# A change to a kernel

A Trainium2 kernel in raw Bass. Each change is traced through the code before it is run; then its result is given, and at the end why.

## The inputs

The reference program's inputs, by name, type and shape:

~~~text
L0_attn_x: float32 [2, 1024, 256]
L0_attn_wq: float32 [256, 256]
L0_attn_wk: float32 [256, 256]
L0_attn_wv: float32 [256, 256]
L0_attn_wo: float32 [256, 256]
L0_attn_fq1_w: float32 [16, 16]
L0_attn_fq1_b: float32 [16]
L0_attn_fq2_w: float32 [16, 16]
L0_attn_fq2_b: float32 [16]
L0_attn_fk1_w: float32 [16, 16]
L0_attn_fk1_b: float32 [16]
L0_attn_fk2_w: float32 [16, 16]
L0_attn_fk2_b: float32 [16]
L0_attn_norm_w: float32 [16]
L0_ffn_ln1_w: float32 [256]
L0_ffn_wq: float32 [256, 2048]
L0_ffn_wk: float32 [256, 512]
L0_ffn_wv: float32 [256, 512]
L0_ffn_wo: float32 [2048, 256]
L0_ffn_ln2_w: float32 [256]
L0_ffn_gate_w: float32 [256, 8]
L0_ffn_w1: float32 [8, 256, 1024]
L0_ffn_w2: float32 [8, 1024, 256]
L0_ffn_w3: float32 [8, 256, 1024]
~~~

## The kernel

This version passes the check below. Parts that the changes do not touch are left out, as marked.

~~~python
from contextlib import ExitStack
import concourse.bass as bass
from concourse import mybir
F32 = mybir.dt.float32
F32R = mybir.dt.float32r
BF16 = mybir.dt.bfloat16
U32 = mybir.dt.uint32
ALU = mybir.AluOpType
ACT = mybir.ActivationFunctionType
AX = mybir.AxisListType
P = 128
D = 256
KB = D // P
BATCH, SEQ = 2, 1024
NT = BATCH * SEQ // P
# ... lines 16 to 18 left out
NH, NKV, DH = 32, 8, 64
G = NH // NKV
E, F = 8, 1024
FB = F // P
TOPK = 2
UR = 3
FIRST = 9
FULL, MIXED = 24, 3
NS = FIRST + FULL + MIXED
UNIT = P // 2
LOADS = FULL + 2 * MIXED
RUN = LOADS // UR
FOUND = FULL + 3 * MIXED
PLAN = ["F"] * 7 + (["M"] + ["F"] * 6) * 2 + ["M"] + ["F"] * 5
AGAIN = 4
SETTLED = NS - AGAIN
# ... lines 35 to 42 left out
ROWS = 4
# ... lines 44 to 46 left out
STEP_ITEM = ["H0", "H1", "H2", "V2", "F0", "F1", "F2", "V1"]
def item_of(t):
    n, ct = divmod(t, TB)
    kind, i = STEP_ITEM[ct]
# ... lines 51 to 70 left out
def expert_slots():
    slots, fulls, load, mixed = [((x,), x % UR * (FIRST // UR) + x // UR) for x in range(FIRST)], [0] * UR, FIRST, 0
    for kind in PLAN:
# ... lines 74 to 82 left out
SLOTS = expert_slots()
UNIT_OF_LOAD = {x - FIRST: 2 * (column - FIRST) + side for loads, column in SLOTS[FIRST:] for side, x in enumerate(loads)}
UNIT_RUNS = sum(i < UR or UNIT_OF_LOAD[i] != UNIT_OF_LOAD[i - UR] + 2 for i in range(LOADS))
ADDED = [0]
# ... lines 87 to 90 left out
def build(nc, a, out):
    ctx = ExitStack()
    with ctx:
        def sb(name, shape, dt=F32):
            return ctx.enter_context(nc.sbuf_tensor(name, shape, dt))
# ... lines 96 to 113 left out
        def S(name):
            if name not in sems:
                sems[name] = ctx.enter_context(nc.semaphore(name))
            return sems[name]
        bank = [ctx.enter_context(nc.psum_tensor(f"bank{i}", [P, 512], F32)) for i in range(4)]
        wide = ctx.enter_context(nc.psum_tensor("wide", [P, 4, 512], F32))
        x_all = sb("x_all", [P, NT, D])
        acc = sb("acc", [P, NT, D])
# ... lines 122 to 194 left out
        vt = sb("vt", [P, 2, TB, DH])
# ... lines 196 to 236 left out
        full = sb("full", [P, 2, E, NT])
# ... lines 238 to 251 left out
        prod = sb("prod", [P, TOPK, BATCH, E, TB])
# ... lines 253 to 258 left out
        slotei = sb("slotei", [1, FIRST + LOADS], mybir.dt.int32)
# ... lines 260 to 262 left out
        freshi = sb("freshi", [1, FIRST + LOADS], mybir.dt.int32)
        hundreds = sb("hundreds", [P, 2, NT])
        unitno = sb("unitno", [1, FIRST + LOADS])
        restart = sb("restart", [P, E, TB])
        C = TOPK * NT
# ... lines 268 to 279 left out
        torow = sb("torow", [P, NS + MIXED], U32)
# ... lines 281 to 285 left out
        tileno = sb("tileno", [P, NT], BF16)
        token1 = sb("token1", [P, 1])
        nowhere = sb("nowhere", [P, 1])
        relu = [spare[:, i * 4 * P:(i + 1) * 4 * P] for i in range(2)]
        gated = spare[:, 8 * P:(8 + FB) * P].rearrange("p (f c) -> p f c", f=FB)
        xs_sb = [spare[:, (16 + KB * u) * P:(16 + KB * (u + 1)) * P] for u in range(UR)]
# ... lines 292 to 297 stand in the diff
            def sb_early(name, shape, dt):
                return early.enter_context(nc.sbuf_tensor(name, shape, dt))
            khi = sb_early("khi", [P, 3 * HALF], F32R)
            klo = sb_early("klo", [P, 3 * HALF], F32R)
            qhl = sb_early("qhl", [P, G, 3 * HALF], F32R)
        gturn = sb("gturn", [P, FB, P])
# ... lines 304 to 308 left out
        wpart = sb("wpart", [P, FOUND])
        shifted = sb("shifted", [P, MIXED])
        wshifted = sb("wshifted", [P, MIXED])
        passed = sb("passed", [1, LOADS, 2 * E])
# ... lines 313 to 318 stand in the diff
        last_rstd = sb("last_rstd", [P, AGAIN])
        y_sb = [sb(f"y_sb{u}", [P, D]) for u in range(UR)]
        first_hT = spare[:, 0:KB * TB * P].rearrange("p (k n) -> p k n", k=KB)
        first_places = wq_g[:].rearrange("p i k n -> p (i k n)").bitcast(BF16).rearrange("p (c x) -> p c x", c=TOPK * TB)
# ... lines 323 to 329 left out
        def _(sp):
            for n, w in enumerate(("wq", "wk", "wv", "wo")):
                sp.dma_start(wnat[:, n], a[f"L0_attn_{w}"].rearrange("(k p) d -> p k d", p=P)).then_inc(S("wnat_loaded"), 16)
            for t, w in ((ln1, "ln1_w"), (ln2, "ln2_w")):
                for k in range(KB):
                    sp.dma_start(t[:, k:k + 1], a[f"L0_ffn_{w}"][k * P:(k + 1) * P].rearrange("(e o) -> e o", o=1)).then_inc(S("ln_loaded"), 16)
            sp.dma_start(gate[:], a["L0_ffn_gate_w"].rearrange("(k p) e -> p k e", p=P)).then_inc(S("ln_loaded"), 16)
# ... lines 337 to 340 left out
            def load_group(g):
                sp.dma_start(wq_g[:, g % 2], wq_v[:, :, g * (G * DH):(g + 1) * (G * DH)]).then_inc(S(f"w_loaded{g % 2}"), 16)
                sp.dma_start(wkv_g[:, g % 2, :, 0:DH], wk_v[:, :, g * DH:(g + 1) * DH]).then_inc(S(f"w_loaded{g % 2}"), 16)
                sp.dma_start(wkv_g[:, g % 2, :, DH:2 * DH], wv_v[:, :, g * DH:(g + 1) * DH]).then_inc(S(f"w_loaded{g % 2}"), 16)
            load_group(0)
            load_group(1)
            sp.wait_ge(S("ao_psum"), TB)
            for u in range(2):
                for g in range(NKV):
# ... lines 350 to 355 stand in the diff
            w1_v = a["L0_ffn_w1"].rearrange("e (k p) f -> p e k f", p=P)
            w3_v = a["L0_ffn_w3"].rearrange("e (k p) f -> p e k f", p=P)
            w2_v = a["L0_ffn_w2"].rearrange("e (f p) d -> p e f d", p=P)
            h_v = hbuf[0:NT * P].rearrange("(t p) d -> p t d", p=P)
            t_v = tbuf.rearrange("(t p) d -> p t d", p=P)
            sp.wait_ge(S("acc_done"), BATCH * NKV * TB - TB)
            sp.dma_start(h_v[:, 0:TB], acc[:, 0:TB]).then_inc(S("h_stored"), 16)
            def store_rows(i):
                sp.wait_ge(S("t_ready"), i + 1)
                rows = rT_all[:, i % 2, i // 2 * SEQ:(i // 2 + 1) * SEQ].rearrange("p (t c) -> p t c", t=4)
                sp.dma_start(t_v[:, i * 4:(i + 1) * 4], rows).then_inc(S("t_stored"), 16)
            def load_w1(u, e, fresh):
                sp.dma_start(w1_e[u], w1_v[:, bass.ds(e, 1)].rearrange("p o k f -> p (o k) f"), cond=fresh != 0).then_inc(S(f"w1_loaded{u}"), 16)
            def load_w3(u, e, fresh):
                sp.dma_start(w3_e[u], w3_v[:, bass.ds(e, 1)].rearrange("p o k f -> p (o k) f"), cond=fresh != 0).then_inc(S(f"w3_loaded{u}"), 16)
            def load_w2(u, e, fresh):
                sp.dma_start(w2_e[u], w2_v[:, bass.ds(e, 1)].rearrange("p o f d -> p (o f) d"), cond=fresh != 0).then_inc(S(f"w2_loaded{u}"), 16)
            store_rows(0)
            store_rows(1)
            sp.wait_ge(S("slots_known"), 1)
            for load in range(FIRST):
                u = load % UR
                slot = u * (FIRST // UR) + load // UR
                e = sp.value_load(slotei[0:1, slot:slot + 1], min_val=0, max_val=E - 1)
                fresh = sp.value_load(freshi[0:1, slot:slot + 1], min_val=0, max_val=1)
                if load == 0:
                    sp.wait_ge(S("pT_psum"), blocks_before(TILES - 1))
                if load == 2:
                    sp.wait_ge(S("o2_psum"), TILES)
                if load >= UR:
                    sp.wait_ge(S(f"load_used{u}"), load // UR)
                load_w1(u, e, fresh)
                if load == 1:
                    sp.wait_ge(S("o2_psum"), TILES - 1)
                load_w3(u, e, fresh)
                if load == 0:
                    sp.wait_ge(S("pT_psum"), blocks_before(TILES))
                load_w2(u, e, fresh)
                if load == 2:
                    sp.wait_ge(S("acc_done"), BATCH * NKV * TB)
                    sp.dma_start(h_v[:, TB:NT], acc[:, TB:NT]).then_inc(S("h_stored"), 16)
                if load == 7:
# ... lines 398 to 404 stand in the diff
                    e = sp.value_load(slotei[0:1, bass.ds(slot, 1)], min_val=0, max_val=E - 1)
                    fresh = sp.value_load(freshi[0:1, bass.ds(slot, 1)], min_val=0, max_val=1)
# ... lines 407 to 415 stand in the diff
        def _(gp):
            nc.gpsimd.memset(ident[:], 0.0).then_inc(S("constants_ready"), 1)
            nc.gpsimd.memset(tri[:], 1.0).then_inc(S("constants_ready"), 1)
# ... lines 419 to 423 left out
            nc.gpsimd.iota(hundreds[:, 0], [[P, NT]], base=0, channel_multiplier=0,
                           allow_small_or_imprecise_dtypes=True).then_inc(S("constants_ready"), 1)
            nc.gpsimd.iota(hundreds[:, 1], [[P, NT]], base=UNIT, channel_multiplier=0,
# ... lines 427 to 431 left out
            nc.gpsimd.iota(tileno[:], [[1, NT]], base=0, channel_multiplier=0,
                           allow_small_or_imprecise_dtypes=True).then_inc(S("constants_ready"), 1)
            nc.gpsimd.iota(token1[:], [[0, 1]], base=1, channel_multiplier=1,
                           allow_small_or_imprecise_dtypes=True).then_inc(S("constants_ready"), 1)
            nc.gpsimd.iota(nowhere[:], [[0, 1]], base=NT * P + 1, channel_multiplier=1,
                           allow_small_or_imprecise_dtypes=True).then_inc(S("constants_ready"), 1)
# ... lines 438 to 443 stand in the diff
                                    pattern=[[-1, P]], channel_multiplier=1).then_inc(S("constants_ready"), 1)
            nc.gpsimd.affine_select(out=tri[:], in_=tri[:], compare_op=ALU.is_ge, fill=0.0, base=0,
                                    pattern=[[1, P]], channel_multiplier=-1).then_inc(S("constants_ready"), 1)
# ... lines 447 to 450 left out
            nc.gpsimd.memset(starts[:, FIRST:FIRST + LOADS:RUN], 1.0).then_inc(S("constants_ready"), 1)
            gp.wait_ge(S("constants_ready"), 23)
            nc.gpsimd.affine_select(out=headmask[:], in_=headmask[:], compare_op=ALU.is_ge, fill=0.0, base=DK - 1,
                                    pattern=[[DK, HB]], channel_multiplier=-1).then_inc(S("constants_ready"), 1)
            nc.gpsimd.tensor_copy(rep[:], ident[0:DK, 0:DK].rearrange("p (o e) -> p o e", o=1).to_broadcast([DK, HB, DK])).then_inc(S("constants_ready"), 1)
            nc.gpsimd.memset(vp[:], 0.0).then_inc(S("constants_ready"), 1)
            nc.gpsimd.memset(state[:], 0.0).then_inc(S("constants_ready"), 1)
            gp.wait_ge(S("constants_ready"), NCONST - 3)
            nc.gpsimd.tensor_scalar(bd[:], headmask[:].rearrange("p (h o) -> p h o", o=1).to_broadcast([P, HB, DK]), 1.0 / DK, None, ALU.mult).then_inc(S("constants_ready"), 1)
            nc.gpsimd.tensor_tensor(rowpairs[:], headmask[:, 0:2 * HR], headmask[:, 2 * HR:4 * HR], ALU.add).then_inc(S("constants_ready"), 1)
            gp.wait_ge(S("constants_ready"), NCONST - 1)
# ... lines 462 to 464 left out
            for u in range(UR):
                at = 0
                while at < RUN:
                    first = UNIT_OF_LOAD[at * UR + u]
                    run = 1
                    while at + run < RUN and UNIT_OF_LOAD[(at + run) * UR + u] == first + 2 * run:
                        run += 1
                    nc.gpsimd.iota(unitno[:, FIRST + u * RUN + at:FIRST + u * RUN + at + run], [[2, run]], base=first, channel_multiplier=0,
                                   allow_small_or_imprecise_dtypes=True).then_inc(S("constants_ready"), 1)
                    at += run
            def power(i, n, dst, src, asked, given):
                gp.wait_ge(S(asked), i + 1)
                nc.gpsimd.tensor_tensor(dst, src, neghalf[:].to_broadcast([P, n]), ALU.pow).then_inc(S(given), 1)
            def x_power(part):
                gp.wait_ge(S("ve_x"), part + 1)
                dst = x_part(hrstd, part)
                nc.gpsimd.tensor_tensor(dst, x_part(hve, part), neghalf[:].rearrange("p (o t) -> p o t", o=1).to_broadcast(dst.shape), ALU.pow).then_inc(S("rstd_x"), 1)
            x_power(0)
            def pair_step(s):
                front, mid, back = s < TB, 1 <= s <= TB, 2 <= s <= TB + 1
                if back:
                    power(s - 2, BATCH, rstds["ao"], ves["ao"], "ve_ao", "rstd_ao")
                    gp.wait_ge(S("aon_ready"), s - 1)
                    xb = x_pairs(x_all, s - 2)
                    nc.gpsimd.tensor_tensor(xb, xb, aon, ALU.add).then_inc(S("x1_ready"), 1)
                if mid and s < TB:
                    gp.wait_ge(S("o_psum"), s)
                    gp.wait_ge(S("kvt_ready"), s)
                    nc.gpsimd.tensor_tensor(state, state, kvt, ALU.add).then_inc(S("state_ready"), 1)
                if front:
                    gp.wait_ge(S("qT_ready"), s + 1)
                    if s:
                        gp.wait_ge(S("scores1"), 2 * s - 1)
                    nc.gpsimd.tensor_tensor(qx[:, 0].rearrange("p b h c -> p h b c"), qT[:, 0].rearrange("p (o b) c -> p o b c", o=1).to_broadcast([P, HR, BATCH, P]),
                                            rowmask[:].rearrange("p (h o q) -> p h o q", o=1, q=1).to_broadcast([P, HR, BATCH, P]), ALU.mult).then_inc(S("qx0_ready"), 1)
# ... lines 500 to 504 left out
            def double(n, half):
                i = n * 2 + half
                cols = slice(place_in_half(n, half), place_in_half(n, half) + HALF)
                gp.wait_ge(S("khi_ready"), i + 1)
                if i:
                    gp.wait_ge(S("k_doubled"), i)
                nc.gpsimd.tensor_copy(khi[DH:P, cols], khi[0:DH, cols]).then_inc(S("khi_doubled"), 1)
                gp.wait_ge(S("khi_doubled"), i + 1)
                gp.wait_ge(S("klo_ready"), i + 1)
                nc.gpsimd.tensor_copy(klo[DH:P, cols], klo[0:DH, cols]).then_inc(S("k_doubled"), 1)
            for s in range(TB + 2):
                pair_step(s)
                if s == TB - 1:
                    gp.wait_ge(S("v_psum"), TB)
                    nc.gpsimd.memset(causal, 0.0).then_inc(S("causal_ready"), 1)
                    gp.wait_ge(S("causal_ready"), 1)
                    nc.gpsimd.affine_select(out=causal[:, SEQ - P:SEQ], in_=causal[:, SEQ - P:SEQ], compare_op=ALU.is_ge, fill=MASKED, base=0,
                                            pattern=[[-1, P]], channel_multiplier=1).then_inc(S("causal_ready"), 1)
                if s == TB:
                    gp.wait_ge(S("rstd_y"), TB - 1)
                    double(0, 0)
                    gp.wait_ge(S("k_doubled"), 1)
# ... lines 527 to 530 left out
            gp.wait_ge(S("k_doubled"), 2 * NSEQ)
            power(0, TB, hrstd[:, 0:TB], hve[:, 0:TB], "ve_h", "rstd_h")
            def gather(e):
                u, slot = e % UR, SLOTS[e][1]
# ... lines 535 to 546 stand in the diff
                gather(e)
            gp.wait_ge(S("rows_ready"), 2)
            gp.wait_ge(S("h_stored"), 32)
            for e in range(NS):
                u = e % UR
                parts, slot = SLOTS[e]
                if e == 2:
                    power(1, TB, hrstd[:, TB:NT], hve[:, TB:NT], "ve_h", "rstd_h")
                if e + UR == FIRST:
                    gp.wait_ge(S("t_stored"), 16 * 4)
                    gp.wait_ge(S("rows_ready"), 3)
                if e + UR < NS:
                    gp.wait_ge(S("sT_psum"), e + 1)
                    gather(e + UR)
                if e == FIRST:
                    gp.wait_ge(S("rows_ready"), 4)
# ... lines 563 to 583 stand in the diff
                    if e:
                        gp.wait_ge(S("added"), ADDED[e] + 16 * side)
                    nc.gpsimd.indirect_dma_start(out=hbuf, out_offset=bass.IndirectOffsetOnAxis(ap=torow[:, column:column + 1], axis=0),
                                                 in_=y_sb[u][:], in_offset=None, compute_op=ALU.add).then_inc(S("added"), 16)
            gp.wait_ge(S("stored"), 16 * (NT // 2))
            for i in range(AGAIN):
                column = SLOTS[SETTLED + i][1]
                gp.wait_ge(S("final_ready"), i + 1)
                if i:
                    gp.wait_ge(S("final_stored"), 16 * i)
                nc.gpsimd.indirect_dma_start(out=out.rearrange("b s d -> (b s) d"), out_offset=bass.IndirectOffsetOnAxis(ap=torow[:, column:column + 1], axis=0),
                                             in_=hrow[i][:], in_offset=None, bounds_check=NT * P - 1, oob_is_err=False, compute_op=ALU.bypass).then_inc(S("final_stored"), 16)
            gp.wait_ge(S("final_stored"), 16 * AGAIN)
        @block.scalar
        def _(act):
            x_tiles = x_all[:].rearrange("p (b t) d -> p b t d", b=BATCH)
# ... lines 600 to 620 left out
            def evacuate_features():
                for n in range(4):
                    act.wait_ge(S("wfeat_psum"), n + 1)
                    nc.scalar.copy(wfeat[:, n], wide[:, n, :].rearrange("p (k d) -> p k d", k=KB)).then_inc(S("wfeat_ready"), 1)
            def whole(x):
                return x.rearrange("p k b c -> p (k b c)")
            def normal_x(s):
# ... lines 628 to 630 left out
                xt, nmrs, stds = x_pairs(x_all, s), x_pairs_of(xnmr, s), x_pairs_of(hrstd, s)
# ... lines 632 to 634 left out
            def pair_step(s):
# ... lines 636 to 691 left out
                if back:
                    tile = x_pairs(acc, s - 2)
                    act.wait_ge(S("y_ready"), s - 1)
# ... lines 695 to 741 left out
            def evacuate_rows(i):
                act.wait_ge(S("hT_psum"), i + 1)
                nc.scalar.copy(hT_part(2 * i, 2), bank_of(f"rows{i}").rearrange("p (k c) -> p k c", k=KB)).then_inc(S("hT0_ready"), 1)
# ... lines 745 to 796 left out
            def root(q):
                cols = slice(4 * q, 4 * q + 4)
                act.wait_ge(S("mean_f"), q + 1)
                nc.scalar.activation(hve[:, cols], hmean[:, cols, 1], ACT.Sqrt, bias=eps[:, 0:1]).then_inc(S("std_f"), 1)
            def root_of(i):
                act.wait_ge(S("mean_f"), 4 + i + 1)
                nc.scalar.activation(last_std[:, i:i + 1], last_mean[:, i, 1:2], ACT.Sqrt, bias=eps[:, 0:1]).then_inc(S("std_f"), 1)
            def normal_h(q):
                act.wait_ge(S("nmr_ready"), q + 1)
                for i in range(4 * q, 4 * q + 4):
                    ins = nc.scalar.activation(acc[:, i], acc[:, i], ACT.Identity, scale=hrstd[:, i:i + 1], bias=nmr[:, i:i + 1])
                    if i % 2:
                        ins.then_inc(S("fn_ready"), 1)
            evacuate_slot(0, 1)
            for e in range(NS):
                u = e % UR
                parts, slot = SLOTS[e]
                for half in range(2):
                    act.wait_ge(S("up_psum"), e * 2 + half + 1)
# ... lines 816 to 845 stand in the diff
                if e == 0 or e == FIRST:
                    act.wait_ge(S("weights_known"), 1 if e == 0 else 2)
                if e >= UR:
                    act.wait_ge(S("added"), ADDED[e - UR + 1])
                nc.scalar.activation(y_sb[u][:], bank[u][:, 0:D], ACT.Copy, scale=wrow[:, slot:slot + 1]).then_inc(S(f"y_ready{u}"), 1)
# ... lines 851 to 855 left out
                        scale_row(TB + (e - 3) * 4 + i)
                if e == 4:
                    exponent_of_second(1)
# ... lines 859 to 864 stand in the diff
        def _(v):
            def tiles_of(part):
                return [i for i in range(NT) if (i % TB > 0) == part]
            def x_statistics(part, tiles, loaded):
                v.wait_ge(S(loaded), 16 * BATCH)
                for i in tiles:
                    ins = nc.vector.bn_stats(stf[:, i], x_all[:, i])
# ... lines 872 to 889 left out
            for n in range(4):
                ins = nc.vector.tensor_tensor(fdiagT[:, n], bank[0][:, n * DK:(n + 1) * DK].rearrange("p (o e) -> p o e", o=1).to_broadcast([P, HB, DK]),
                                              headmask[:].rearrange("p (h o) -> p h o", o=1).to_broadcast([P, HB, DK]), ALU.mult)
# ... lines 893 to 907 left out
            def mask(s, half):
                k, jj = half // 2, half % 2
                v.wait_ge(S("scores1"), 2 * s + k + 1)
                nc.vector.tensor_tensor(sm[:, k, 2 * jj:2 * jj + 2].rearrange("p j b h c -> p (j b h) c"),
                                        wide[:, 2 * jj:2 * jj + 2].rearrange("p a (h c) -> p (a h) c", c=P),
                                        tri[:].rearrange("p (o c) -> p o c", o=1).to_broadcast([P, HB, P]), ALU.mult).then_inc(S("sm_ready"), 1)
            def pair_step(s):
# ... lines 915 to 919 left out
                if back:
                    i = s - 1
                    xb, yb = x_pairs(x_all, s - 2), x_pairs(acc, s - 2)
# ... lines 923 to 962 left out
                if back:
# ... lines 964 to 966 left out
                    ins.then_inc(S("y_ready"), 1)
# ... lines 968 to 974 left out
                if back:
                    v.wait_ge(S("yss_ready"), i)
                    nc.vector.tensor_scalar(ves["y"], ysum[:], 1.0 / D, EPS, ALU.mult, ALU.add).then_inc(S("ve_y"), 1)
# ... lines 978 to 990 left out
            def low_part(item):
# ... lines 992 to 998 left out
                elif i == 0:
                    v.wait_ge(S("khi_ready"), n * 2 + half + 1)
                    v.wait_ge(S("vT_ready"), n * 2 + half + 1)
                    nc.vector.tensor_tensor(klo[0:DH, at:at + HALF], src[0:DH], khi[0:DH, at:at + HALF].bitcast(F32), ALU.subtract).then_inc(S("klo_ready"), 1)
# ... lines 1003 to 1027 left out
            def step(ins):
                steps[0] += 1
                ins.then_inc(S("router_steps"), 1)
                v.wait_ge(S("router_steps"), steps[0])
            def over_tiles(x):
                return x.rearrange("p (e o) -> p e o", o=1).to_broadcast([P, E, TB])
            def over_all(x):
                return x.rearrange("p (b e o) -> p b e o", b=1, o=1).to_broadcast([P, BATCH, E, TB])
            def over_slots(x, n):
                return x.rearrange("p (c o) -> p c o", o=1).to_broadcast([P, x.shape[1], n])
            def tiles_in(s):
                return slice(s * TB, (s + 1) * TB)
            def take_rows(i):
                v.wait_ge(S("hT_psum"), i + 1)
                nc.vector.tensor_copy(hT_part(2 * i, 2), bank_of(f"rows{i}").rearrange("p (k c) -> p k c", k=KB)).then_inc(S("hT1_ready"), 1)
# ... lines 1043 to 1045 left out
            def mean_square(s):
                v.wait_ge(S("hss_ready"), s + 1)
                nc.vector.tensor_scalar(hve[:, tiles_in(s)], hss[:, tiles_in(s)], 1.0 / D, EPS, ALU.mult, ALU.add).then_inc(S("ve_h"), 1)
# ... lines 1049 to 1056 left out
            def pick_two(s):
                step(nc.vector.tensor_copy(topf[:, tiles_in(s)], topi[:, tiles_in(s), 0:TOPK]))
                for k in range(TOPK):
                    ins = nc.vector.tensor_tensor(pick[:, k, s], over_tiles(experts[:]),
                                                  topf[:, tiles_in(s), k].rearrange("p (o t) -> p o t", o=1).to_broadcast([P, E, TB]), ALU.is_equal)
# ... lines 1062 to 1069 left out
            def rank_all(s):
                step(nc.vector.tensor_tensor(rank[:, s], upto[:, s], ranked[:, 1], ALU.subtract))
                step(nc.vector.tensor_tensor(rank[:, s], rank[:, s], ranked[:, 0], ALU.add))
            def spread_of(s):
                v.wait_ge(S("rstd_h"), s + 1)
                step(nc.vector.tensor_tensor(spread[:, s], top[:, tiles_in(s), 1], top[:, tiles_in(s), 0], ALU.subtract))
                nc.vector.tensor_tensor(spread[:, s], spread[:, s], hrstd[:, tiles_in(s)], ALU.mult).then_inc(S("spread_ready"), 1)
            def shares_of(s):
# ... lines 1078 to 1081 left out
                cs = slice(s * TOPK * TB, (s + 1) * TOPK * TB)
                whole_share = shares[:, s].rearrange("p k t -> p (k t)")
                step(nc.vector.tensor_copy(wsplit[:, 0, cs], whole_share))
                step(nc.vector.tensor_tensor(wrest[:, 0, cs], whole_share, wsplit[:, 0, cs], ALU.subtract))
                step(nc.vector.tensor_copy(wsplit[:, 1, cs], wrest[:, 0, cs]))
# ... lines 1087 to 1094 stand in the diff
                for b in batches:
                    for k in range(TOPK):
                        ins = nc.vector.tensor_reduce(row[:, b, k], prod[:, k, b].rearrange("p e t -> p t e"), AX.X, ALU.add)
                step(ins)
                step(nc.vector.tensor_scalar(row[:, bs], row[:, bs], -1.0, None, ALU.add))
            def split_rows(batches):
                cs = slice(batches[0] * TOPK * TB, (batches[-1] + 1) * TOPK * TB)
                bs = slice(batches[0], batches[-1] + 1)
                step(nc.vector.tensor_copy(rowi[:, bs], row[:, bs]))
                rows = rowi[:, bs].rearrange("p b k t -> p (b k t)")
                nc.vector.tensor_scalar(sloti[:, cs], rows, 7, None, ALU.logical_shift_right)
                step(nc.vector.tensor_scalar(posi[:, cs], rows, P - 1, None, ALU.bitwise_and))
                nc.vector.tensor_copy(posf[:, cs], posi[:, cs])
                step(nc.vector.tensor_copy(slotf[:, cs], sloti[:, cs]))
            def mark_places(i, dst):
                cs = slice(i * TB, (i + 1) * TB)
                nc.vector.tensor_tensor(dst, places[:].rearrange("p (o c) -> p o c", o=1).to_broadcast([P, TB, P]),
                                        over_slots(posf[:, cs], P), ALU.is_equal).then_inc(S("inplace_ready"), 1)
            def mark_slots(slots, values, batches, n):
                cs = slice(0, (batches[-1] + 1) * TOPK * TB)
                count = (batches[-1] + 1) * TOPK * TB
                step(nc.vector.tensor_tensor(slots[:], slotnob[:, 0:n].rearrange("p (o s) -> p o s", o=1).to_broadcast([P, count, n]), over_slots(slotf[:, cs], n), ALU.is_equal))
                nc.vector.tensor_scalar(values[:, :, 1], slots[:], token1[:, 0:1], None, ALU.mult)
                for b in batches:
                    for k in range(TOPK):
                        cs = slice((b * TOPK + k) * TB, (b * TOPK + k + 1) * TB)
# ... lines 1121 to 1126 left out
            def name_slots(ls):
# ... lines 1128 to 1130 left out
                nc.vector.tensor_copy(freshi[:, ls], loads[:, ls])
                nc.vector.tensor_copy(slotei[:, ls], slotm[:, ls]).then_inc(S("slots_known"), 1)
            def first_router(t, at):
# ... lines 1134 to 1148 left out
                if when == (5, 0):
# ... lines 1150 to 1152 left out
                    step(nc.vector.tensor_tensor(further[:, 0], upto[:, 0, :, TB - 1:TB].to_broadcast([P, E, TB]),
# ... lines 1154 to 1198 left out
            def second_router(e):
# ... lines 1200 to 1276 left out
                if e == 6:
# ... lines 1278 to 1287 left out
                    elsewhere = slice(NS, NS + MIXED)
                    for rows, columns in ((upper, both), (lower, elsewhere)):
                        nc.vector.tensor_scalar(torow[rows, columns], ones[rows, 0:MIXED], nowhere[rows, 0:1], -1.0, ALU.mult, ALU.add)
                    for rows, columns, source in ((slice(0, P), mine, mine), (lower, both, both), (upper, elsewhere, both)):
                        ins = nc.vector.scalar_tensor_tensor(out=torow[rows, columns], in0=tok1[rows, source], scalar=-1.0, in1=away[rows, source], op0=ALU.add, op1=ALU.add)
# ... lines 1293 to 1297 left out
                if e == 8:
# ... lines 1299 to 1303 left out
                    nc.vector.tensor_copy(wrow[:, mine], wpart[:, 0:FULL])
# ... lines 1305 to 1307 left out
            for t in range(TILES + 2):
# ... lines 1309 to 1325 left out
                if weighing:
                    n, ct = divmod(t - 2, TB)
                    v.wait_ge(S("proj2"), t - 1)
                    at = acc[:, n % BATCH * TB + ct]
                    nc.vector.tensor_tensor(at, bank[2][:, 2 * P:2 * P + D], at, ALU.add).then_inc(S("acc_done"), 1)
# ... lines 1331 to 1333 left out
            def statistics(q):
                tiles = range(4 * q, 4 * q + 4)
                v.wait_ge(S(f"h_loaded{q}"), 16)
                for i in tiles:
                    ins = nc.vector.bn_stats(stf[:, i], acc[:, i])
                step(ins)
                for i in tiles:
                    ins = nc.vector.bn_aggr(hmean[:, i], stf[:, i])
                ins.then_inc(S("mean_f"), 1)
            def scale_of(q):
                cols = slice(4 * q, 4 * q + 4)
                v.wait_ge(S("std_f"), q + 1)
# ... lines 1346 to 1360 stand in the diff
                nc.vector.bn_aggr(last_mean[:, i], last_st[:, i]).then_inc(S("mean_f"), 1)
# ... lines 1362 to 1369 stand in the diff
                for half in range(2):
                    v.wait_ge(S("relu_ready"), e * 2 + half + 1)
# ... lines 1372 to 1402 stand in the diff
        @block.tensor
        def _(pe):
            mm = nc.tensor.matmul
            pe.wait_ge(S("constants_ready"), NCONST)
            pe.wait_ge(S("wnat_loaded"), 64)
            for w, to in ((2, bank[1]), (3, bank[2])):
                for k in range(KB):
                    for f in range(KB):
                        ins = nc.tensor.transpose(to[:, (k * KB + f) * P:(k * KB + f + 1) * P], wnat[:, w, f, k * P:(k + 1) * P], ident[:])
# ... lines 1412 to 1414 left out
            def turn(to, src, given):
                for k in range(KB):
                    for b in range(BATCH):
                        ins = nc.tensor.transpose(to[:, (k * BATCH + b) * P:(k * BATCH + b + 1) * P], src(k, b), ident[:])
# ... lines 1419 to 1425 left out
            for n in range(4):
                if n == 2:
                    turn_xn(0)
                for k in range(KB):
                    for f in range(KB):
                        ins = mm(wide[:, n, (k * KB + f) * P:(k * KB + f + 1) * P], wnat[:, n // 2, f, k * P:(k + 1) * P],
# ... lines 1432 to 1435 left out
            def pair_step(s, front, mid, last):
                def feature(to, n, given):
                    if s == 0:
                        pe.wait_ge(S("wfeat_ready"), n + 1)
                    for f in range(KB):
                        for k in range(KB):
                            ins = mm(to[:, f * BATCH * P:(f + 1) * BATCH * P], wfeat[:, n, k, f * P:(f + 1) * P],
                                     xnT[:, k].rearrange("p b c -> p (b c)"), start=(k == 0), stop=(k == KB - 1))
                    ins.then_inc(S(given), 1)
                def linear_score(k):
# ... lines 1446 to 1448 left out
                    for b in range(BATCH):
                        for j in range(ROWS):
                            rows = slice(j * P // ROWS, (j + 1) * P // ROWS)
                            ins = mm(wide[:, j, b * HR * P:(b + 1) * HR * P], kT[rows, k, b], qx[rows, k, b].rearrange("p h c -> p (h c)"), start=True, stop=True)
# ... lines 1453 to 1556 left out
            def project(item):
                n, i, half = item
                wait_bank(item)
                to = bank_of(item)
# ... lines 1561 to 1618 left out
            def turn_part(t, p):
                for m in third(t, p):
                    wait_bank((t, m))
                    to = bank_of((t, m))
# ... lines 1623 to 1639 left out
            def ranks_of(s, to):
                flat = picked[:, s].rearrange("p e t -> p (e t)")
                mm(to[:, 0:E * TB], tri[:], flat, start=True, stop=True)
                mm(to[:, E * TB:2 * E * TB], ones[:], flat, start=True, stop=True).then_inc(S("ranks_psum"), 1)
# ... lines 1644 to 1651 left out
            def route(what):
                wait_bank(what)
                to = bank_of(what)
# ... lines 1655 to 1720 left out
            def route_second(e):
# ... lines 1722 to 1727 left out
                if e < 2:
                    for x in range(2):
                        to = bank[(e + 1 + x) % UR]
# ... lines 1731 to 1749 left out
                if e == 8:
                    pe.wait_ge(S("router_steps"), reached["worth_shares1"])
                    pe.wait_ge(S("y_ready0"), 3)
                    find(1, free, worth, slice(2, 5), FOUND)
# ... lines 1754 to 1759 left out
            def full_slot(e, load):
                u, w = e % UR, load % UR
                for half in range(2):
                    for at, weights, loaded, name in ((0, w1_e[w], "w1_loaded", "up_psum"), (2, w3_e[w], "w3_loaded", "gate_psum")):
                        if half == 0:
                            pe.wait_ge(S(f"{loaded}{w}"), 16 * (load // UR + 1))
                        for f in range(4):
                            for k in range(KB):
                                ins = mm(wide[:, at + half, f * P:(f + 1) * P], weights[:, k, (half * 4 + f) * P:(half * 4 + f + 1) * P], sT[u][:, k],
# ... lines 1769 to 1772 left out
                if e >= UR:
                    pe.wait_ge(S(f"y_ready{u}"), e // UR)
                for f in range(FB):
                    if f % 4 == 0:
                        pe.wait_ge(S("gated_ready"), e * 2 + f // 4 + 1)
                    ins = mm(bank[u][:, 0:D], gated[:, f], w2_e[w][:, f], start=(f == 0), stop=(f == FB - 1))
                ins.then_inc(S(f"load_used{w}"), 1)
            def mixed_slot(e, loads, turned):
                u = e % UR
                def both(at, half, weights, name):
                    for k in range(KB):
                        for side, load in enumerate(loads):
                            rows = slice(side * UNIT, (side + 1) * UNIT)
                            ins = mm(wide[rows, at + half, :], sT[u][:, k, rows], weights[load % UR][:, k, half * 4 * P:(half + 1) * 4 * P],
                                     start=(k == 0), stop=(k == KB - 1))
                    ins.then_inc(S(name), 1)
                def turn_gated(half):
                    pe.wait_ge(S("gated_ready"), e * 2 + half + 1)
                    for f in range(4):
                        ins = nc.tensor.transpose(wide[:, half, f * P:(f + 1) * P], gated_tok[:, (half * 4 + f) * P:(half * 4 + f + 1) * P], ident[:])
                    ins.then_inc(S("gturn_psum"), 1)
                def down(half):
                    pe.wait_ge(S("gturn_ready"), turned + half + 1)
                    for f in range(half * 4, half * 4 + 4):
                        for side, load in enumerate(loads):
                            rows = slice(side * UNIT, (side + 1) * UNIT)
                            ins = mm(bank[u][rows, 0:D], gturn[:, f, rows], w2_e[load % UR][:, f], start=(f == 0), stop=(f == FB - 1))
                            if f == FB - 1:
                                ins.then_inc(S(f"load_used{load % UR}"), 1)
# ... lines 1802 to 1804 left out
                for load in loads:
                    pe.wait_ge(S(f"w3_loaded{load % UR}"), 16 * (load // UR + 1))
                both(2, 0, w3_e, "gate_psum")
                both(0, 1, w1_e, "up_psum")
# ... lines 1809 to 1819 stand in the diff
                pe.wait_ge(S("sT_ready"), e + 1)
                if e:
                    pe.wait_ge(S("gated_ready"), e * 2)
                if len(loads) == 1:
                    full_slot(e, loads[0])
                else:
                    mixed_slot(e, loads, 2 * (column - FIRST - FULL))
# ... lines 1827 to 1829 left out
def kernel(**inputs):
# ... lines 1831 to 1835 left out
    for name in _INS:
        x = _np.ascontiguousarray(inputs[name])
        arrays[f"in_{name}"] = x
        aps[name] = nc.dram_tensor(f"in_{name}", x.shape, mybir.dt.from_np(x.dtype), kind="ExternalInput").ap()
    out = nc.dram_tensor("out_0", (BATCH, SEQ, D), F32, kind="ExternalOutput").ap()
# ... lines 1841 to 1843 left out
~~~

## The check

Each version is built for the chip and then run in the instruction-level simulator with its race detector on. The run must end, and the outputs must be finite and agree with the reference within bounds. A version can fail by a data race, a semaphore race, a deadlock, NaN or inf, wrong values, a read of memory that it has not written, or a refusal by the build. The simulator fills memory that was never written with NaN and refuses most reads of bytes that still belong to an earlier tile. The race detector takes semaphore waits and drains, with what follows from them, as order. Queue order serves between TensorE's matmuls and transposes, except in the row-tile case below; on another engine it does not order a compute instruction's write after an earlier compute instruction's read, whatever the distance. It also counts as data races, when nothing orders them, two engines on one PSUM bank and 32-partition quadrant, reads included; two matmuls from different row tiles of one tiling mode into one bank and quadrant; and two Pool instructions in which different Q7 cores both read or both write the same 16 partitions, the cores being counted from each operand's start partition. A wait on an engine's compute instruction covers its earlier compute instructions. Most reads of SBUF or PSUM bytes last written under another tensor's name are refused, padding included.

## Change 1, to the kernel above

~~~diff
--- before.py
+++ after.py
@@ -292,6 +292,7 @@
         sT = [spare[:, (24 + KB * u) * P:(24 + KB * (u + 1)) * P].rearrange("p (k c) -> p k c", k=KB) for u in range(UR)]
         gated_tok = spare[:, 8 * P:(8 + FB) * P]
         tbuf = nc.dram_tensor("tbuf", (NT * P, D), F32, kind="Internal").ap()
+        ybuf = nc.dram_tensor("ybuf", (NT * P + P, D), F32, kind="Internal").ap()
         xbuf = nc.dram_tensor("xbuf", (NT * P, D), F32, kind="Internal").ap()
         hbuf = nc.dram_tensor("hbuf", (NT * P + P, D), F32, kind="Internal").ap()
         with ExitStack() as early:
@@ -313,6 +314,7 @@
         nmr = sb("nmr", [P, NT])
         hrow = [sb(f"hrow{i}", [P, D]) for i in range(AGAIN)]
         xrow = [sb(f"xrow{i}", [P, D]) for i in range(AGAIN)]
+        yrow = [vt[:].rearrange("p a b c -> p (a b c)")[:, i * D:(i + 1) * D] for i in range(AGAIN)]
         last_st = sb("last_st", [P, AGAIN, 6])
         last_mean = sb("last_mean", [P, AGAIN, 2])
         last_std = sb("last_std", [P, AGAIN])
@@ -350,6 +352,9 @@
                     sp.dma_start(wo2[u * DH:(u + 1) * DH, g], wo_v[u][:, g]).then_inc(S("wo2_loaded"), 16)
             sp.wait_ge(S("x1_ready"), TB)
             sp.dma_start(xbuf.rearrange("(t p) d -> p t d", p=P), x_all[:]).then_inc(S("x_stored"), 16)
+            sp.wait_ge(S("y_cleared"), 1)
+            for i in range(NT + 1):
+                sp.dma_start(ybuf[i * P:(i + 1) * P], prod[:].rearrange("p k b e t -> p (k b e t)")).then_inc(S("y_cleared"), 16)
             for g in range(2, NKV):
                 sp.wait_ge(S("projected"), 6 * BATCH * (g - 1))
                 load_group(g)
@@ -398,7 +403,15 @@
                     store_rows(2)
                     store_rows(3)
             sp.wait_ge(S("slots_known"), 2)
-            with sp.Fori(0, RUN) as it:
+            def load_last(u):
+                slot = FIRST + u * RUN + RUN - 1
+                sp.wait_ge(S(f"load_used{u}"), RUN - 1 + FIRST // UR)
+                e = sp.value_load(slotei[0:1, slot:slot + 1], min_val=0, max_val=E - 1)
+                fresh = sp.value_load(freshi[0:1, slot:slot + 1], min_val=0, max_val=1)
+                load_w1(u, e, fresh)
+                load_w3(u, e, fresh)
+                load_w2(u, e, fresh)
+            with sp.Fori(0, RUN - 1) as it:
                 for u in range(UR):
                     sp.wait_ge(S(f"load_used{u}"), it + FIRST // UR)
                     slot = it + (FIRST + u * RUN)
@@ -407,9 +420,16 @@
                     load_w1(u, e, fresh)
                     load_w3(u, e, fresh)
                     load_w2(u, e, fresh)
+            for u in range(UR - 1):
+                load_last(u)
+            sp.wait_ge(S("added"), ADDED[SETTLED])
+            for q in range(4):
+                tiles = slice(q * (NT // 4), (q + 1) * (NT // 4))
+                sp.dma_start(acc[:, tiles], h_v[:, tiles]).then_inc(S(f"h_loaded{q}"), 16)
+            load_last(UR - 1)
             out_v = out.rearrange("b (t p) d -> p (b t) d", p=P)
             for q in range(NT // 2):
-                sp.wait_ge(S("out_ready"), q + 1)
+                sp.wait_ge(S("fn_low" if q % 2 == 0 else "fn_high"), q // 2 + 1)
                 sp.dma_start(out_v[:, 2 * q:2 * q + 2], x_all[:, 2 * q:2 * q + 2]).then_inc(S("stored"), 16)
             sp.wait_ge(S("stored"), 16 * (NT // 2))
         @block.gpsimd
@@ -438,6 +458,7 @@
             nc.gpsimd.memset(ones[:], 1.0).then_inc(S("constants_ready"), 1)
             nc.gpsimd.memset(restart[:], 1.0).then_inc(S("constants_ready"), 1)
             nc.gpsimd.memset(change[:], 0.0).then_inc(S("constants_ready"), 1)
+            nc.gpsimd.memset(prod[:], 0.0).then_inc(S("y_cleared"), 1)
             nc.gpsimd.memset(starts[:], 0.0).then_inc(S("constants_ready"), 1)
             gp.wait_ge(S("constants_ready"), 17)
             nc.gpsimd.affine_select(out=ident[:], in_=ident[:], compare_op=ALU.not_equal, fill=1.0, base=0,
@@ -535,12 +556,12 @@
                 nc.gpsimd.indirect_dma_start(out=xs_sb[u], out_offset=None, in_=tbuf[0:TB * P] if e < FIRST else tbuf,
                                              in_offset=bass.IndirectOffsetOnAxis(ap=fromrow[:, slot:slot + 1], axis=0)).then_inc(S(f"xs_loaded{u}"), 16)
             def gather_rows(to, rows, column, name):
-                nc.gpsimd.indirect_dma_start(out=to[:], out_offset=None, in_=rows,
+                nc.gpsimd.indirect_dma_start(out=to, out_offset=None, in_=rows,
                                              in_offset=bass.IndirectOffsetOnAxis(ap=fromrow[:, column:column + 1], axis=0)).then_inc(S(name), 16)
             def finish(q):
-                for i in (2 * q, 2 * q + 1):
-                    gp.wait_ge(S("fn_ready"), i + 1)
-                    nc.gpsimd.tensor_tensor(x_all[:, 2 * i:2 * i + 2], x_all[:, 2 * i:2 * i + 2], acc[:, 2 * i:2 * i + 2], ALU.add).then_inc(S("out_ready"), 1)
+                gp.wait_ge(S("fn_ready"), 2 * q + 1)
+                tiles = slice(4 * q, 4 * q + 2)
+                nc.gpsimd.tensor_tensor(x_all[:, tiles], x_all[:, tiles], acc[:, tiles], ALU.add).then_inc(S("fn_low"), 1)
             gp.wait_ge(S("t_stored"), 16 * 2)
             gp.wait_ge(S("rows_ready"), 1)
             for e in range(UR):
@@ -563,21 +584,28 @@
                 if e == SETTLED - 4:
                     gp.wait_ge(S("x_stored"), 16)
                     for i in range(AGAIN):
-                        gather_rows(xrow[i], xbuf, SLOTS[SETTLED + i][1], "x_rows")
-                if e >= SETTLED:
-                    gp.wait_ge(S("added"), ADDED[e])
-                    gather_rows(hrow[e - SETTLED], hbuf[0:NT * P], slot, "h_rows")
+                        gather_rows(xrow[i][:], xbuf, SLOTS[SETTLED + i][1], "kept_rows")
                 if e == SETTLED:
-                    for q in range(4):
-                        gp.wait_ge(S(f"h_loaded{q}"), 16)
-                if e == SETTLED + 2:
-                    finish(0)
+                    gp.wait_ge(S("added"), ADDED[SETTLED])
+                    for i in range(AGAIN):
+                        gather_rows(hrow[i][:], hbuf[0:NT * P], SLOTS[SETTLED + i][1], "kept_rows")
+                    gp.wait_ge(S("y_cleared"), 1 + 16 * (NT + 1))
                 if e == NS - 1:
-                    for q in range(1, 4):
-                        finish(q)
+                    gather_rows(yrow[AGAIN - 1], ybuf[0:NT * P], slot, "extra_rows")
                     continue
                 if e >= SETTLED:
-                    gp.wait_ge(S("h_rows"), 16 * (e - SETTLED + 1))
+                    i = e - SETTLED
+                    gp.wait_ge(S(f"y_ready{u}"), e // UR + 1)
+                    if i:
+                        gp.wait_ge(S("extra_rows"), 16 * i)
+                    nc.gpsimd.indirect_dma_start(out=ybuf, out_offset=bass.IndirectOffsetOnAxis(ap=torow[:, slot:slot + 1], axis=0),
+                                                 in_=y_sb[u][:], in_offset=None, compute_op=ALU.add).then_inc(S("extra_added"), 16)
+                    gp.wait_ge(S("extra_added"), 16 * (i + 1))
+                    gather_rows(yrow[i], ybuf[0:NT * P], slot, "extra_rows")
+                    if e == SETTLED + 1:
+                        for q in range(4):
+                            finish(q)
+                    continue
                 gp.wait_ge(S(f"y_ready{u}"), e // UR + 1)
                 for side in range(len(parts)):
                     column = slot + MIXED if side else slot
@@ -816,30 +844,20 @@
                     if e:
                         act.wait_ge(S("gated_ready"), e * 2)
                     nc.scalar.activation(relu[half], wide[:, half, :], ACT.Relu).then_inc(S("relu_ready"), 1)
-                    if (e, half) == (SETTLED + 1, 0):
+                    if (e, half) == (SETTLED + 1, 1):
                         root(0)
                     if (e, half) == (SETTLED + 2, 0):
-                        normal_h(0)
+                        normal_h(1)
                     if (e, half) == (SETTLED + 2, 1):
-                        root(2)
-                        normal_h(1)
+                        root(3)
+                        normal_h(2)
                     if (e, half) == (SETTLED + 3, 0):
-                        root_of(0)
-                        normal_h(2)
-                    if (e, half) == (SETTLED + 3, 1):
-                        normal_h(3)
                         root_of(1)
                 if e + 1 < NS:
                     evacuate_slot((u + 1) % UR, e + 2)
-                if e == SETTLED:
-                    act.wait_ge(S("added"), ADDED[SETTLED])
-                    for q in range(4):
-                        tiles = slice(4 * q, 4 * q + 4)
-                        act.dma_start(acc[:, tiles], hbuf[0:NT * P].rearrange("(t p) d -> p t d", p=P)[:, tiles]).then_inc(S(f"h_loaded{q}"), 16)
-                if e == SETTLED + 1:
-                    root(1)
                 if e == SETTLED + 2:
-                    root(3)
+                    root_of(0)
+                    normal_h(3)
                 if e == NS - 1:
                     continue
                 act.wait_ge(S(f"load_used{parts[-1] % UR}"), parts[-1] // UR + 1)
@@ -859,6 +877,10 @@
                 if e == SETTLED - 1:
                     nc.scalar.activation(gsum[:, 0:1], eps[:], ACT.Sqrt).then_inc(S("table_loaded"), 1)
                     act.wait_ge(S("table_loaded"), 3)
+                if e == SETTLED + 1:
+                    root(1)
+                    normal_h(0)
+                    root(2)
             root_of(2)
             root_of(3)
         @block.vector
@@ -1087,8 +1109,9 @@
                 step(nc.vector.tensor_tensor(wrest[:, 1, cs], wrest[:, 0, cs], wsplit[:, 1, cs], ALU.subtract))
                 step(nc.vector.tensor_copy(wsplit[:, 2, cs], wrest[:, 1, cs]))
             def rows_of(batches):
-                n = len(batches)
                 bs = slice(batches[0], batches[-1] + 1)
+                if batches == [0]:
+                    v.wait_ge(S("y_cleared"), 1 + 16 * (NT + 1))
                 for k in range(TOPK):
                     ins = nc.vector.tensor_tensor(prod[:, k, bs], pick[:, k, bs], place[:, bs], ALU.mult)
                 step(ins)
@@ -1346,15 +1369,19 @@
                 step(nc.vector.reciprocal(hrstd[:, cols], hve[:, cols]))
                 nc.vector.scalar_tensor_tensor(out=nmr[:, cols], in0=hmean[:, cols, 0], scalar=-1.0, in1=hrstd[:, cols],
                                                op0=ALU.mult, op1=ALU.mult).then_inc(S("nmr_ready"), 1)
+            def finish_high(q):
+                v.wait_ge(S("fn_ready"), 2 * q + 2)
+                tiles = slice(4 * q + 2, 4 * q + 4)
+                nc.vector.tensor_tensor(x_all[:, tiles], x_all[:, tiles], acc[:, tiles], ALU.add).then_inc(S("fn_high"), 1)
             def complete(i):
                 e = SETTLED + i
                 (load,), slot = SLOTS[e]
                 u = e % UR
-                v.wait_ge(S("h_rows"), 16 * (i + 1))
-                if i < AGAIN - 1:
-                    v.wait_ge(S(f"y_ready{u}"), e // UR + 1)
-                    step(nc.vector.tensor_tensor(hrow[i][:], hrow[i][:], y_sb[u][:], ALU.add))
-                else:
+                if i == 0:
+                    v.wait_ge(S("kept_rows"), 16 * 2 * AGAIN)
+                v.wait_ge(S("extra_rows"), 16 * (i + 1))
+                step(nc.vector.tensor_tensor(hrow[i][:], hrow[i][:], yrow[i], ALU.add))
+                if i == AGAIN - 1:
                     v.wait_ge(S(f"load_used{load % UR}"), load // UR + 1)
                     step(nc.vector.scalar_tensor_tensor(out=hrow[i][:], in0=bank[u][:, 0:D], scalar=wrow[:, slot:slot + 1], in1=hrow[i][:], op0=ALU.mult, op1=ALU.add))
                 step(nc.vector.bn_stats(last_st[:, i], hrow[i][:]))
@@ -1362,8 +1389,8 @@
             def settle(i):
                 v.wait_ge(S("std_f"), 4 + i + 1)
                 step(nc.vector.reciprocal(last_rstd[:, i:i + 1], last_std[:, i:i + 1]))
-                step(nc.vector.tensor_scalar(hrow[i][:], hrow[i][:], last_mean[:, i, 0:1], last_rstd[:, i:i + 1], ALU.subtract, ALU.mult))
-                v.wait_ge(S("x_rows"), 16 * AGAIN)
+                step(nc.vector.scalar_tensor_tensor(out=hrow[i][:], in0=hrow[i][:], scalar=last_mean[:, i, 0:1], in1=last_rstd[:, i:i + 1].to_broadcast([P, D]),
+                                                    op0=ALU.subtract, op1=ALU.mult))
                 nc.vector.tensor_tensor(hrow[i][:], hrow[i][:], xrow[i][:], ALU.add).then_inc(S("final_ready"), 1)
             for e in range(NS):
                 mixed = len(SLOTS[e][0]) == 2
@@ -1372,31 +1399,33 @@
                     v.wait_ge(S("gate_psum"), e * 2 + half + 1)
                     nc.vector.tensor_tensor(gated_tok[:, half * 4 * P:(half + 1) * 4 * P], wide[:, 2 + half, :], relu[half],
                                             ALU.mult).then_inc(S("gated_ready"), 1)
-                    if mixed:
-                        turned = 2 * (SLOTS[e][1] - FIRST - FULL) + half + 1
-                        v.wait_ge(S("gturn_psum"), turned)
-                        nc.vector.tensor_copy(gturn[:, half * 4:half * 4 + 4].rearrange("p f c -> p (f c)"), wide[:, half, :]).then_inc(S("gturn_ready"), 1)
                     if half == 0 and e == SETTLED + 1:
-                        statistics(1)
+                        statistics(0)
                     if half == 0 and e == SETTLED + 2:
-                        scale_of(1)
+                        scale_of(2)
                         statistics(3)
+                        complete(0)
                     if half == 0 and e == SETTLED + 3:
-                        complete(1)
-                        settle(0)
+                        finish_high(1)
+                        finish_high(2)
+                        settle(1)
+                for half in range(2 if mixed else 0):
+                    v.wait_ge(S("gturn_psum"), 2 * (SLOTS[e][1] - FIRST - FULL) + half + 1)
+                    nc.vector.tensor_copy(gturn[:, half * 4:half * 4 + 4].rearrange("p f c -> p (f c)"), wide[:, half, :]).then_inc(S("gturn_ready"), 1)
                 second_router(e)
-                if e == SETTLED:
-                    statistics(0)
                 if e == SETTLED + 1:
                     scale_of(0)
+                    statistics(1)
                     statistics(2)
+                    scale_of(1)
                 if e == SETTLED + 2:
-                    scale_of(2)
                     scale_of(3)
-                    complete(0)
+                    finish_high(0)
+                    complete(1)
+                    settle(0)
                 if e == SETTLED + 3:
+                    finish_high(3)
                     complete(2)
-                    settle(1)
                     settle(2)
                     complete(3)
                     settle(3)
@@ -1809,11 +1838,11 @@
                 both(2, 1, w3_e, "gate_psum")
                 turn_gated(0)
                 turn_next(e)
+                turn_gated(1)
                 for load in loads:
                     pe.wait_ge(S(f"w2_loaded{load % UR}"), 16 * (load // UR + 1))
                 pe.wait_ge(S(f"y_ready{u}"), e // UR)
                 down(0)
-                turn_gated(1)
                 down(1)
             for e in range(NS):
                 loads, column = SLOTS[e]
~~~

### Trace

1. Hunks in order.
- New DRAM `ybuf` [(NT+1)*P, D].
- `yrow` is four views of `vt`.
- SP clears `ybuf` from `prod` with 17 DMAs on `y_cleared`.
- The SP load loop is cut to RUN-1 trips, with `load_last`; SP reloads `acc` on `h_loaded{q}`; output stores wait on `fn_low`/`fn_high`.
- Pool zeroes `prod` on `y_cleared`.
- `gather_rows` takes an AP, and `finish(q)` adds only the low two tiles.
- Pool end phase: `kept_rows` (8 gathers), scatters into `ybuf` on `extra_added`, gathers on `extra_rows`.
- ACT: the roots and `normal_h` calls are reordered.
- Vector: `rows_of` waits for the clear; `finish_high`, a new `complete`, and `settle` with scalar_tensor_tensor.
- Vector: the `gturn` copies move after both gated halves.
- PE: `turn_gated(1)` moves ahead of `down(0)`.

2. Constants. NT=16, TB=8, D=256, NS=9+24+3=36, SETTLED=32, LOADS=24+6=30, RUN=10. The last five PLAN entries are "F", so e=31..35 carry loads 34..38. `prod` has 2*2*8*8=256 columns, equal to D. `vt` has 2*8*64=1024 columns, equal to 4*D, so `yrow[3]` ends at column 1024. `ybuf` has 2176 rows and 17 DMAs of 128 rows cover it. `nowhere` minus 1 is at most 2048+127=2175, inside.

3. Can `y_cleared` be met by mixed increments? `sp.wait_ge(S("y_cleared"), 1)` precedes every DMA that raises it, so only the memset can meet it. Later waits ask 1+16*17=273, the full total. Vector's write of `prod` is behind `if batches == [0]`; the calls of `rows_of` are left out, so whether a list is passed is not shown. The removed `n` has no reader in the printed body.

4. Does `vt` reuse clash with old readers? The first `yrow` gather is at e=32, after Pool waits on `sT_psum` and `y_ready{u}`, which cover the PE and ACT instructions before them, and after waits on Vector's router work (`rows_ready`). The bytes keep the name `vt`, and the DMA writes them before `complete` reads.

5. SP loads. The Fori runs it=0..8; `load_last(u)` uses slot FIRST+u*10+9 and waits `load_used{u}` at 9+3=12, what trip 9 asked. Load 36 waits for load 33, load 37 for load 34 (e=31), load 38 for load 35 (e=32). The wait on ADDED[32] sits before load 38, used only at e=35, and slots to 31 need none of it. No cycle. The `acc` reload follows ADDED[32], and Pool passed `h_stored` 32 before its first scatter, so the old store has finished reading `acc`.

6. Mixed slots. PE `turn_gated(0)` waits gated_ready 2e+1 and writes bank wide 0; `turn_gated(1)` waits 2e+2 and writes wide 1. The gated product follows relu_ready, so ACT has left both banks. Vector no longer needs gturn_psum before its second gated half, so no loop forms. `down(0)` and `down(1)` wait for `gturn_ready` turned+1 and turned+2, so PE enters the next slot only after Vector has read both banks. `gturn` is rewritten only after gturn_psum of the new slot, which covers PE's older `down`.

7. Statistics order. ACT: root(0) in (33,1); root(1), normal_h(0), root(2) after 33; normal_h(1) in (34,0); root(3), normal_h(2) in (34,1); root_of(0), normal_h(3) after it; root_of(1) in (35,0). Vector: statistics(0) in (33,0); scale_of(0), statistics(1), statistics(2), scale_of(1) after 33; scale_of(2), statistics(3), complete(0) in (34,0); scale_of(3), finish_high(0), complete(1), settle(0) after 34. mean_f counts 1..4 for the tiles and 5.. for the rows; std_f goes 1..4, 5, 6. Each wait finds its producer earlier. Pool's `finish(3)` waits fn_ready 7, from normal_h(3), which needs scale_of(3) and nothing from Pool at e=34. No deadlock.

8. `x_all` halves: Pool takes 4q..4q+1 and Vector 4q+2..4q+3, disjoint. The xbuf store ended before Pool's `x_stored` wait, and `kept_rows` carries that to Vector. SP waits on the matching semaphore. `settle` computes (h-mean)*rstd with a legal SBUF broadcast input.

9. Values: a token in slots 32 and 34 gets y32 at i=0 and y32+y34 at i=2, and the later final scatter overwrites the earlier one. Slot 35 gathers what 32..34 added and Vector adds its own product from `bank[u]`. This sums correctly.

10. `kept_rows`: eight gathers, the only wait is 16*2*4=128, the full total. `extra_added`: Pool waits 16*(i+1) after each scatter, one in flight.

11. Does `extra_rows` also have one gather in flight? e=32, i=0: scatter, wait extra_added 16, gather into `yrow[0]`. e=33, i=1: `gp.wait_ge(S("extra_rows"), 16 * i)` asks 16, then scatter and gather into `yrow[1]`. e=34, i=2: asks 32, scatter, wait extra_added 48, gather into `yrow[2]`, `continue`. e=35: `e + UR < NS` is false (38), neither `SETTLED - 4` nor `SETTLED` matches, and `if e == NS - 1` goes straight to `gather_rows(yrow[AGAIN - 1], ybuf[0:NT * P], slot, "extra_rows")`. No wait for 48 stands between.

12. Who waits there? Vector's `complete(2)`: `v.wait_ge(S("extra_rows"), 16 * (i + 1))`, that is 48, then it reads `yrow[2]`. From 32, the count reaches 48 by any mix of sixteen increments out of the gathers for yrow[2] and yrow[3]. The Trainium skill's DMA page says two in-flight DMAs sharing one semaphore can let such a wait pass before the first has landed, and that the same queue orders nothing. Could Vector hold back the second gather? Pool waits for nothing of Vector's between them. The old code waited `h_rows` 48 in trip e=34 before its fourth gather, and that wait went with the removed block.

13. Remaining: `complete(3)` waits 64, the full total. `final_stored` is waited one at a time.

14. Weighing. Structure, counts and sums hold elsewhere. The one fault is the shared `extra_rows` at e=34 and e=35: a wait for 48 which increments of two unordered gathers can meet, with a possible stale read of `yrow[2]` behind it. It stands in the program whatever the timing, so a semaphore race is the forecast first report.

Verdict before the run: it fails with a semaphore race (chance of passing: 12 in 100).

### Result

The version failed with a semaphore race.

~~~text
SemaphoreRace: DVE (I-9120) waits for semaphore $171 extra_rows >= 48, which can be met by Pool (I-1458) (incremented it to 48) and also by Pool (I-1461) (incremented it to 64): on hardware the wait may pass after either.
~~~

## Trying a fix

Step 11 found this: DVE's `extra_rows` wait for 48 is `complete(2)`'s, I-1458 is likely the gather into `yrow[2]`, and I-1461 the unguarded one into `yrow[3]`. Pool must wait for 48 before that last gather, as earlier trips do through `16 * i`.

~~~diff
--- before.py
+++ after.py
@@ -592,4 +592,5 @@
                     gp.wait_ge(S("y_cleared"), 1 + 16 * (NT + 1))
                 if e == NS - 1:
+                    gp.wait_ge(S("extra_rows"), 16 * (AGAIN - 1))
                     gather_rows(yrow[AGAIN - 1], ybuf[0:NT * P], slot, "extra_rows")
                     continue
~~~

Pool now issues the fourth gather only after `extra_rows` has reached 48 from the first three, so its increments are ordered after those that `complete(2)` counts. The wait asks only for gathers already issued, so it adds no cycle, and it takes no space or count. The risk left is a second fault hidden behind this one, such as a data race on the reused `vt` or on `acc`; steps 4 and 5 argue against both. Chance of passing: 85 in 100.

The patched version passed the check.

The run confirms that the one added wait removes the semaphore race and that the check then finds nothing else; the patched version was not run on a chip. It cures the fault at its place: Pool issues the last gather only once the first three have landed. Given up is that gather's overlap with the one before it. The other printed waits on `extra_rows` need no mending, and the rest of the change stays.

## Why change 1 failed

The Trainium skill's DMA page gives the hazard: with two DMAs in flight on one semaphore, a wait can pass before the first has landed. An increment that a wait does not count is safe when ordered after the wait, or after the increments it counted. Before the change, `gp.wait_ge(S("h_rows"), 16 * (e - SETTLED + 1))` gave that order. A chip could read stale `yrow[2]` (not run).

The trace in hindsight. The forecast was right, and by the true cause. Steps 11 and 12 decided it: their counts agree with the code and with the message, and step 12 also named the removed `h_rows` wait correctly. Step 12 says too much with "the same queue orders nothing": within one ring a later packet's write comes after an earlier packet's read. That does not order the writes of the two gathers, and nothing is ordered across engines, so the finding stands.

Step 3 notes that the calls of `rows_of` are left out. Step 4 rests partly on left-out lines, since not every earlier reader of `vt` is printed. The pass of the patched version settles, for the checker, the doubts on the `vt` reuse, the `y_cleared` total of 273, the mixed-slot reordering and the statistics order. It settles nothing about the chip.

To carry over. When a series of DMAs shares a semaphore and a wait asks for an intermediate count, check on every branch, one made for the last DMA included, that each later DMA is ordered after that wait or after the increments that it counts.
